# First full version of a two-layer graph-attention residual-norm kernel with hand-placed semaphores across five engines

A Trainium2 kernel in raw Bass, reviewed for correctness before it was run.

## The reference

~~~python
import numpy as np
import jax
import jax.numpy as jnp
def _softmax(x, axis=-1):
    return jax.nn.softmax(x, axis=axis)
def _gelu(x):
    return jax.nn.gelu(x, approximate=True)
def _silu(x):
    return jax.nn.silu(x)
def _sigmoid(x):
    return jax.nn.sigmoid(x)
def _layernorm(x, axis=-1, eps=1e-05):
    m = jnp.mean(x, axis=axis, keepdims=True)
    v = jnp.var(x, axis=axis, keepdims=True)
    return (x - m) / jnp.sqrt(v + eps)
def _scatter_add(tgt, idx, src, axis=0):
    return tgt.at[idx].add(src)
def _segment_sum(src, seg, n):
    return jax.ops.segment_sum(src, seg, n)
kernel_name = 'mk_adj_resnorm_d1_adj_r2_bd391c'
def setup_inputs(seed: int=0):
    np.random.seed(seed)
    _w = jnp.asarray
    def _rec_inputs():
        import jax
        import jax.numpy as jnp
        _gk = jax.random.key(seed)
        x = -0.0004039 + 1 * jax.random.normal(jax.random.fold_in(_gk, 1), (64, 128, 384), jnp.float32)
        _w = (1.0 + jnp.arange(128, dtype=jnp.float32)) ** (-0.5)
        _w = _w / _w.mean()
        _pij = jnp.clip(0.125 * _w[:, None] * _w[None, :], 0.0, 1.0)
        _a = jax.random.uniform(jax.random.fold_in(_gk, 2), (64, 128, 128)) < _pij
        _af = _a.astype(jnp.float32)
        adj = _af
        return (x, adj)
    x, adj = _rec_inputs()
    def _L0_gnn_setup():
        import jax, jax.numpy as jnp
        import numpy as np
        B, S, H, L = (32, 256, 384, 2)
        def _layer_norm(z, a, b, eps=0.001):
            mu = jnp.mean(z, axis=-1, keepdims=True)
            sigma = jnp.std(z, axis=-1, keepdims=True, ddof=1)
            return (z - mu) / (sigma + eps) * a + b
        key = jax.random.key(seed)
        ks = jax.random.split(key, 6)
        hidden_state = jax.random.normal(ks[0], (B, S, H), dtype=jnp.float32)
        adjacency_matrix = (jax.random.uniform(ks[1], (B, S, S)) < 0.2).astype(jnp.float32)
        W_left = 0.05 * jax.random.normal(ks[2], (L, H, H), dtype=jnp.float32)
        W_right = 0.05 * jax.random.normal(ks[3], (L, H, H), dtype=jnp.float32)
        W_lin = 0.05 * jax.random.normal(ks[4], (L, H, H), dtype=jnp.float32)
        b_lin = jnp.zeros((L, H), dtype=jnp.float32)
        ln_a = jnp.ones((L, H), dtype=jnp.float32)
        ln_b = jnp.zeros((L, H), dtype=jnp.float32)
        return {'hidden_state': hidden_state, 'adjacency_matrix': adjacency_matrix, 'W_left': W_left, 'W_right': W_right, 'W_lin': W_lin, 'b_lin': b_lin, 'ln_a': ln_a, 'ln_b': ln_b}
    _L0_gnn_all = _L0_gnn_setup()
    _L0_gnn_in = {k: v for k, v in _L0_gnn_all.items() if k in ('W_left', 'W_right', 'W_lin', 'b_lin', 'ln_a', 'ln_b')}
    del _L0_gnn_all
    return {'x': x, 'adj': adj, 'L0_gnn_W_left': _L0_gnn_in['W_left'], 'L0_gnn_W_right': _L0_gnn_in['W_right'], 'L0_gnn_W_lin': _L0_gnn_in['W_lin'], 'L0_gnn_b_lin': _L0_gnn_in['b_lin'], 'L0_gnn_ln_a': _L0_gnn_in['ln_a'], 'L0_gnn_ln_b': _L0_gnn_in['ln_b']}
def reference(x, adj, L0_gnn_W_left, L0_gnn_W_right, L0_gnn_W_lin, L0_gnn_b_lin, L0_gnn_ln_a, L0_gnn_ln_b):
    import jax
    import jax.numpy as jnp
    def _L0_gnn_ref(hidden_state, adjacency_matrix, W_left, W_right, W_lin, b_lin, ln_a, ln_b):
        import jax, jax.numpy as jnp
        import numpy as np
        B, S, H, L = (32, 256, 384, 2)
        def _layer_norm(z, a, b, eps=0.001):
            mu = jnp.mean(z, axis=-1, keepdims=True)
            sigma = jnp.std(z, axis=-1, keepdims=True, ddof=1)
            return (z - mu) / (sigma + eps) * a + b
        temper = float(np.sqrt(H))
        adj = adjacency_matrix
        adj_tri = jnp.triu(adj, k=1)
        diag_mask = jnp.triu(adj, k=0) - adj_tri
        h = hidden_state
        for l in range(L):
            m_left = jnp.einsum('bsh,oh->bso', h, W_left[l])
            m_right = jnp.einsum('bsh,oh->bso', h, W_right[l])
            u_left = jnp.einsum('bih,bjh->bij', h, m_left) / temper
            u_right = jnp.einsum('bih,bjh->bij', h, m_right) / temper
            u = u_left * adj_tri + u_left * diag_mask + u_right * jnp.swapaxes(adj_tri, 1, 2)
            delta_exp_u = jnp.exp(u) * adj
            attention = delta_exp_u / (jnp.sum(delta_exp_u, axis=2, keepdims=True) + 1e-10)
            h_lin = jnp.einsum('bsh,oh->bso', h, W_lin[l]) + b_lin[l]
            ctx = jnp.matmul(attention, h_lin)
            h = jax.nn.relu(_layer_norm(ctx, ln_a[l], ln_b[l]))
        return h
    x = _layernorm(x + _L0_gnn_ref(x, adj, L0_gnn_W_left, L0_gnn_W_right, L0_gnn_W_lin, L0_gnn_b_lin, L0_gnn_ln_a, L0_gnn_ln_b), axis=-1)
    return x
_drawn_inputs = setup_inputs
def setup_inputs(seed=0):
    import zlib
    import numpy as np
    out = dict(_drawn_inputs(seed))
    spreads = {'L0_gnn_b_lin': (0.0, 0.1), 'L0_gnn_ln_a': (1.0, 0.2), 'L0_gnn_ln_b': (0.0, 0.1)}
    factors = {}
    for name, (base, spread) in spreads.items():
        noise = np.random.default_rng([zlib.crc32(name.encode()), seed]).standard_normal(out[name].shape)
        drawn = base * np.exp(spread * noise) if base else spread * noise
        out[name] = jnp.asarray(drawn.astype(out[name].dtype))
    for name, factor in factors.items():
        out[name] = (out[name] * factor).astype(out[name].dtype)
    return out
~~~

## The kernel

A first version; none has passed the check yet.

The kernel runs both attention layers, the residual add and the final normalisation for 64 graphs, in sixteen groups of four, with two groups interleaved so that one unit's projections overlap the previous unit's softmax and context. Each fp32 product is built from float32r high and low pieces with three matmuls. Scores are kept transposed so that the exponentials feed the context matmul directly, and a column of ones yields the softmax denominator, which is folded into the layer norm. Weights are staged once through buffers that the main loop uses later.

~~~python
from contextlib import ExitStack
from math import sqrt
import concourse.bass as bass
from concourse import mybir
ALU = mybir.AluOpType
ACT = mybir.ActivationFunctionType
F32 = mybir.dt.float32
F32R = mybir.dt.float32r
P = 128
def gnn_resnorm_kernel(nc, x, adj, w_left, w_right, w_lin, b_lin, ln_a, ln_b, out):
    B, S, H = x.shape
    L = w_left.shape[0]
    G = 4
    KC = H // P
    NO = 2 * KC
    PAIRS = B // G // 2
    HV = H + 2
    assert S == P and L == 2 and B % (2 * G) == 0
    SCALE = 1.0 / sqrt(H)
    BESSEL = sqrt(H / (H - 1))
    x_g = x.rearrange("(g q) s h -> g s q h", q=G)
    adj_g = adj.rearrange("(g q) s t -> g s q t", q=G)
    out_g = out.rearrange("(g q) s h -> g s q h", q=G)
    with ExitStack() as ctx:
        def sb(name, shape, dt=F32):
            return ctx.enter_context(nc.sbuf_tensor(name, shape, dt))
        def sem(name):
            return ctx.enter_context(nc.semaphore(name))
        w_hi = [[sb(f"w{d}{l}_hi", [P, KC, H], F32R) for d in "LR"] for l in range(L)]
        w_lo = [[sb(f"w{d}{l}_lo", [P, KC, H], F32R) for d in "LR"] for l in range(L)]
        wlin_hi = [sb(f"wlinT{l}_hi", [P, KC, H], F32R) for l in range(L)]
        wlin_lo = [sb(f"wlinT{l}_lo", [P, KC, H], F32R) for l in range(L)]
        hT_hi = [sb(f"hT_hi{i}", [P, KC, G, P], F32R) for i in range(2)]
        hT_lo = [sb(f"hT_lo{i}", [P, KC, G, P], F32R) for i in range(2)]
        n_hi = sb("n_hi", [P, KC, G, 2, P], F32R)
        n_lo = sb("n_lo", [P, KC, G, 2, P], F32R)
        v_hi = [sb(f"v_hi{i}", [P, G, HV], F32R) for i in range(2)]
        v_lo = [sb(f"v_lo{i}", [P, G, HV], F32R) for i in range(2)]
        e_hi = sb("e_hi", [P, G, P], F32R)
        e_lo = sb("e_lo", [P, G, P], F32R)
        um = sb("um", [P, 2, 2, 2, P])
        ex = sb("ex", [P, 2, 2, P])
        vb = sb("vb", [P, 2, H])
        h_full = sb("h_full", [P, 2, G * P])
        adjT = [sb(f"adjT{s}", [P, G, P]) for s in range(2)]
        mask = [sb(f"mask{s}", [P, G, 2, P]) for s in range(2)]
        adj_in = [sb(f"adj_in{s}", [P, G, P]) for s in range(2)]
        x_in = [sb(f"x_in{s}", [P, G, H]) for s in range(2)]
        x_res = sb("x_res", [P, G, H])
        c_sb = [sb(f"c_sb{i}", [P, G, HV]) for i in range(2)]
        y_out = sb("y_out", [P, G, H])
        b_bc = sb("b_bc", [P, L, H])
        a1_bc = sb("a1_bc", [P, H])
        b1_bc = sb("b1_bc", [P, H])
        a0_col = sb("a0_col", [P, KC])
        b0_col = sb("b0_col", [P, KC])
        ident = sb("ident", [P, P])
        half = sb("half", [P, G])
        mhalf = sb("mhalf", [P, G])
        bn = sb("bn", [P, G, 6])
        mv = sb("mv", [P, G, 2])
        std = sb("std", [P, G])
        den = sb("den", [P, G])
        den2 = sb("den2", [P, G])
        gain = sb("gain", [P, G])
        shift = sb("shift", [P, G])
        fbn = sb("fbn", [P, G, 6])
        fmv = sb("fmv", [P, G, 2])
        fvar = sb("fvar", [P, G])
        rstd = sb("rstd", [P, G])
        def bank(name):
            return ctx.enter_context(nc.psum_tensor(name, [P, 512], F32))
        ps_v = [bank(f"ps_v{i}") for i in range(2)]
        ps_n = [bank(f"ps_n{i}") for i in range(2)]
        ps_u = [bank(f"ps_u{i}") for i in range(2)]
        ps_c = bank("ps_c")
        ps_t = bank("ps_t")
        d_x = [sem(f"d_x{s}") for s in range(2)]
        d_adj = [sem(f"d_adj{s}") for s in range(2)]
        d_xres = sem("d_xres")
        d_out = sem("d_out")
        d_w = [sem(f"d_w{i}") for i in range(3 * L)]
        d_small = sem("d_small")
        ident0 = sem("ident0")
        const_ready = sem("const_ready")
        pe_w = sem("pe_w")
        act_whi = sem("act_whi")
        dve_wlo = sem("dve_wlo")
        pe_t = sem("pe_t")
        pe_at = sem("pe_at")
        pe_v = sem("pe_v")
        pe_n = sem("pe_n")
        pe_u = sem("pe_u")
        pe_c = sem("pe_c")
        act_h = sem("act_h")
        act_thi = sem("act_thi")
        act_at = sem("act_at")
        act_vhi = sem("act_vhi")
        act_nhi = sem("act_nhi")
        act_exp = sem("act_exp")
        act_ehi = sem("act_ehi")
        act_c = sem("act_c")
        act_norm = sem("act_norm")
        dve_tlo = sem("dve_tlo")
        dve_vb = sem("dve_vb")
        dve_nlo = sem("dve_nlo")
        dve_um = sem("dve_um")
        dve_us = sem("dve_us")
        dve_bn = sem("dve_bn")
        dve_mv = sem("dve_mv")
        dve_den = sem("dve_den")
        dve_den2 = sem("dve_den2")
        dve_gain = sem("dve_gain")
        dve_shift = sem("dve_shift")
        dve_y = sem("dve_y")
        dve_fbn = sem("dve_fbn")
        dve_fmv = sem("dve_fmv")
        dve_fvar = sem("dve_fvar")
        dve_out = sem("dve_out")
        pool_vlo = sem("pool_vlo")
        pool_e = sem("pool_e")
        pool_elo = sem("pool_elo")
        pool_std = sem("pool_std")
        pool_rstd = sem("pool_rstd")
        pool_za = sem("pool_za")
        pool_z = sem("pool_z")
        pool_mask = sem("pool_mask")
        def need(eng, s, n):
            if not isinstance(n, int) or n > 0:
                eng.wait_ge(s, n)
        def run(eng, step):
            step(-1, 3, False, True, False, False)
            for u in range(4):
                step(0, u, True, True, u > 0, False)
            with eng.Fori(1, PAIRS - 1) as pair:
                for u in range(4):
                    step(pair, u, True, True, True, u < 2)
            for u in range(4):
                step(PAIRS - 1, u, True, u < 3, True, u < 2)
            step(PAIRS, 0, False, False, True, True)
            step(PAIRS, 1, False, False, False, True)
        block = ctx.enter_context(nc.Block())
        @block.sync
        def _(sp):
            w_src = [w_lin[0], w_left[0], w_right[0], w_lin[1], w_left[1], w_right[1]]
            stage = [c_sb[0][:, 0:3, 0:H], c_sb[1][:, 0:3, 0:H], y_out[:, 0:3, :], x_res[:, 0:3, :],
                     c_sb[1][:, 0:3, 0:H], y_out[:, 0:3, :]]
            def load_w(i):
                sp.dma_start(stage[i], w_src[i].rearrange("(c p) h -> p c h", p=P)).then_inc(d_w[i], 16)
            sp.dma_start(x_in[0][:, :, :], x_g[0]).then_inc(d_x[0], 16)
            load_w(0)
            load_w(1)
            load_w(2)
            sp.dma_start(adj_in[0][:, :, :], adj_g[0]).then_inc(d_adj[0], 16)
            sp.dma_start(b_bc[:, :, :], b_lin.rearrange("(o l) h -> o l h", o=1).to_broadcast([P, L, H]))\
                .then_inc(d_small, 16)
            with nc.allow_non_contiguous_dma(reason="384 words, once"):
                sp.dma_start(a0_col[:, :], ln_a[0].rearrange("(c p) -> p c", p=P)).then_inc(d_small, 16)
                sp.dma_start(b0_col[:, :], ln_b[0].rearrange("(c p) -> p c", p=P)).then_inc(d_small, 16)
            sp.dma_start(a1_bc[:, :], ln_a[1:2].to_broadcast([P, H])).then_inc(d_small, 16)
            sp.dma_start(b1_bc[:, :], ln_b[1:2].to_broadcast([P, H])).then_inc(d_small, 16)
            sp.dma_start(x_in[1][:, :, :], x_g[1]).then_inc(d_x[1], 16)
            sp.dma_start(adj_in[1][:, :, :], adj_g[1]).then_inc(d_adj[1], 16)
            load_w(3)
            sp.wait_ge(dve_wlo, 4)
            load_w(4)
            sp.wait_ge(dve_wlo, 5)
            load_w(5)
            def step(pair, u, this, after, before, before2):
                slot = u % 2
                if this and after and u == 0:
                    need(sp, pe_t, 3 * (4 * pair + 1))
                    sp.dma_start(x_in[0][:, :, :], x_g[2 * pair + 2]).then_inc(d_x[0], 16)
                    need(sp, pe_at, 2 * pair + 1)
                    need(sp, pool_mask, 2 * (2 * pair + 1))
                    sp.dma_start(adj_in[0][:, :, :], adj_g[2 * pair + 2]).then_inc(d_adj[0], 16)
                if before2:
                    need(sp, dve_y, 4 * (2 * (pair - 1) + slot + 1))
                if before2 and u == 0:
                    sp.dma_start(x_res[:, :, :], x_g[2 * pair - 1]).then_inc(d_xres, 16)
                if this and u == 1:
                    if isinstance(pair, int) and pair == 0:
                        sp.wait_ge(dve_wlo, 9)
                    sp.dma_start(x_res[:, :, :], x_g[2 * pair]).then_inc(d_xres, 16)
                if this and after and u == 0 or this and after and u == 1:
                    if u == 1:
                        need(sp, pe_t, 3 * (4 * pair + 2))
                        sp.dma_start(x_in[1][:, :, :], x_g[2 * pair + 3]).then_inc(d_x[1], 16)
                        need(sp, pe_at, 2 * pair + 2)
                        need(sp, pool_mask, 2 * (2 * pair + 2))
                        sp.dma_start(adj_in[1][:, :, :], adj_g[2 * pair + 3]).then_inc(d_adj[1], 16)
                if before2:
                    need(sp, dve_out, 4 * (2 * (pair - 1) + slot + 1))
                    sp.dma_start(out_g[2 * (pair - 1) + slot], y_out[:, :, :]).then_inc(d_out, 16)
            def last_pair(pair, u, this, after, before, before2):
                if isinstance(pair, int) and pair == PAIRS - 1:
                    if u == 0:
                        step(pair, 0, False, False, before, before2)
                    elif u == 1:
                        sp.wait_ge(dve_y, 4 * (2 * (pair - 1) + 2))
                        sp.dma_start(x_res[:, :, :], x_g[2 * pair]).then_inc(d_xres, 16)
                        sp.wait_ge(dve_out, 4 * (2 * (pair - 1) + 2))
                        sp.dma_start(out_g[2 * (pair - 1) + 1], y_out[:, :, :]).then_inc(d_out, 16)
                else:
                    step(pair, u, this, after, before, before2)
            run(sp, last_pair)
            sp.wait_ge(d_out, 16 * 2 * PAIRS)
        @block.tensor
        def _(pe):
            def product3(dst, parts, first, last):
                s_hi, s_lo, m_hi, m_lo = parts
                nc.tensor.matmul(dst, s_hi, m_hi, start=first, stop=False)
                nc.tensor.matmul(dst, s_hi, m_lo, start=False, stop=False)
                return nc.tensor.matmul(dst, s_lo, m_hi, start=False, stop=last)
            def wlin_transposes(l, stage):
                pe.wait_ge(d_w[3 * l], 16)
                for c in range(KC):
                    if l > 0 or c > 0:
                        pe.wait_ge(dve_wlo, 5 * l + c)
                    for o in range(KC):
                        last = nc.tensor.transpose(ps_c[:, o * P:(o + 1) * P],
                                                   stage[:, o, c * P:(c + 1) * P], ident[:, :])
                    last.then_inc(pe_w, 1)
            def step(pair, u, this, after, before, before2):
                k = 4 * pair + u
                layer, hb = u // 2, u % 2
                pb = (u + 1) % 2
                first_unit = isinstance(pair, int) and k == 0
                def values(q):
                    if q == 0:
                        need(pe, dve_tlo, 3 * (k + 1))
                    need(pe, dve_vb, 4 * k + q - 1)
                    for c in range(KC):
                        last = product3(ps_v[q % 2][:, 0:H],
                                        (hT_hi[hb][:, c, q, :], hT_lo[hb][:, c, q, :],
                                         wlin_hi[layer][:, c, :], wlin_lo[layer][:, c, :]),
                                        c == 0, c == KC - 1)
                    last.then_inc(pe_v, 1)
                def projection(o):
                    ch, side = divmod(o, 2)
                    need(pe, dve_nlo, 6 * k + o - 1)
                    for c in range(KC):
                        last = product3(ps_n[o % 2][:, :],
                                        (w_hi[layer][side][:, c, ch * P:(ch + 1) * P],
                                         w_lo[layer][side][:, c, ch * P:(ch + 1) * P],
                                         hT_hi[hb][:, c, :, :], hT_lo[hb][:, c, :, :]),
                                        c == 0, c == KC - 1)
                    last.then_inc(pe_n, 1)
                def scores(q):
                    if q == 0:
                        need(pe, dve_nlo, 6 * (k + 1))
                    if q % 2 == 0:
                        need(pe, dve_um, 2 * (k - 1) + q // 2 + 1)
                    for c in range(KC):
                        last = product3(ps_u[q // 2][:, (q % 2) * 256:(q % 2) * 256 + 256],
                                        (hT_hi[hb][:, c, q, :], hT_lo[hb][:, c, q, :],
                                         n_hi[:, c, q, :, :], n_lo[:, c, q, :, :]),
                                        c == 0, c == KC - 1)
                    if q % 2:
                        last.then_inc(pe_u, 1)
                def context(q):
                    need(pe, pool_elo, 2 * (k - 1) + q // 2 + 1)
                    need(pe, pool_vlo, 4 * (k - 1) + q + 1)
                    need(pe, act_vhi, 4 * (k - 1) + q + 1)
                    need(pe, act_c, 4 * (k - 1) + q)
                    product3(ps_c[:, 0:HV], (e_hi[:, q, :], e_lo[:, q, :], v_hi[pb][:, q, :],
                                             v_lo[pb][:, q, :]), True, True).then_inc(pe_c, 1)
                def transposes(c):
                    if u in (0, 3):
                        tp = pair + (u == 3)
                        src = x_in[pb]
                        if c == 0:
                            need(pe, d_x[pb], 16 * (tp + 1))
                    else:
                        src = c_sb[pb]
                        if c == 0:
                            need(pe, act_norm, 4 * k)
                    if c:
                        if u in (0, 3):
                            need(pe, dve_tlo, 3 * (k + 1) + c)
                        else:
                            need(pe, act_h, 3 * (2 * pair + u - 1) + c)
                    elif u == 0:
                        need(pe, act_at, 2 * pair + 1)
                    elif u == 1:
                        need(pe, act_at, 2 * pair + 2)
                    elif u == 2:
                        need(pe, act_h, 3 * (2 * pair + 1))
                    else:
                        need(pe, act_h, 3 * (2 * pair + 2))
                    for q in range(G):
                        last = nc.tensor.transpose(ps_t[:, q * P:(q + 1) * P],
                                                   src[:, q, c * P:(c + 1) * P], ident[:, :])
                    last.then_inc(pe_t, 1)
                def adj_transposes():
                    if u in (0, 3):
                        tp = pair + (u == 3)
                        need(pe, d_adj[pb], 16 * (tp + 1))
                        need(pe, dve_tlo, 3 * (k + 2))
                        for q in range(G):
                            last = nc.tensor.transpose(ps_t[:, q * P:(q + 1) * P],
                                                       adj_in[pb][:, q, :], ident[:, :])
                        last.then_inc(pe_at, 1)
                if first_unit:
                    pe.wait_ge(dve_wlo, 5)
                if this:
                    values(0)
                    values(1)
                    values(2)
                if before:
                    context(0)
                if this:
                    values(3)
                if before:
                    context(1)
                if this:
                    projection(0)
                if before:
                    context(2)
                if this:
                    projection(1)
                if before:
                    context(3)
                if this:
                    for o in range(2, NO):
                        projection(o)
                if first_unit:
                    wlin_transposes(1, x_res)
                for q in range(G):
                    if after and q < KC:
                        transposes(q)
                    if after and q == KC:
                        adj_transposes()
                    if this:
                        scores(q)
            pe.wait_ge(const_ready, 1)
            wlin_transposes(0, c_sb[0])
            run(pe, step)
        @block.scalar
        def _(act):
            def split_hi(piece_out, piece_in):
                nc.scalar.activation(piece_out, piece_in, ACT.Copy).then_inc(act_whi, 1)
            def wlin_hi_parts(l):
                for c in range(KC):
                    act.wait_ge(pe_w, KC * l + c + 1)
                    split_hi(wlin_hi[l][:, c, :], ps_c[:, 0:H])
            def w_hi_parts(l, stage):
                for side in range(2):
                    act.wait_ge(d_w[3 * l + 1 + side], 16)
                    split_hi(w_hi[l][side][:, :, :], stage[side])
            def step(pair, u, this, after, before, before2):
                k = 4 * pair + u
                hb, pb = u % 2, (u + 1) % 2
                first_unit = isinstance(pair, int) and k == 0
                def exponent(p):
                    need(act, dve_us, 2 * (k - 1) + p + 1)
                    nc.scalar.activation(ex[:, p], ex[:, p], ACT.Exp, scale=SCALE).then_inc(act_exp, 1)
                def e_high(p):
                    need(act, pool_e, 2 * (k - 1) + p + 1)
                    need(act, pe_c, 4 * (k - 2) + 2 * p + 2)
                    nc.scalar.activation(e_hi[:, 2 * p:2 * p + 2, :], ex[:, p], ACT.Copy)\
                        .then_inc(act_ehi, 1)
                def v_high(q):
                    need(act, dve_vb, 4 * k + q + 1)
                    need(act, pe_c, 4 * (k - 2) + q + 1)
                    nc.scalar.activation(v_hi[hb][:, q, 0:H], vb[:, q % 2, :], ACT.Copy)\
                        .then_inc(act_vhi, 1)
                def c_copy(q):
                    need(act, pe_c, 4 * (k - 1) + q + 1)
                    if u in (0, 3):
                        pass
                    nc.scalar.activation(c_sb[pb][:, q, :], ps_c[:, 0:HV], ACT.Copy).then_inc(act_c, 1)
                def n_high(o):
                    ch, side = divmod(o, 2)
                    need(act, pe_n, 6 * k + o + 1)
                    need(act, pe_u, 2 * k)
                    nc.scalar.activation(n_hi[:, ch, :, side, :],
                                         ps_n[o % 2][:, :].rearrange("p (q i) -> p q i", q=G),
                                         ACT.Copy).then_inc(act_nhi, 1)
                def normalize(q):
                    if q == 0:
                        need(act, dve_shift, k)
                    nc.scalar.activation(c_sb[pb][:, q, 0:H], c_sb[pb][:, q, 0:H], ACT.Identity,
                                         bias=shift[:, q:q + 1], scale=gain[:, q:q + 1])\
                        .then_inc(act_norm, 1)
                def h_high(c):
                    need(act, pe_t, 3 * (k + 1) + c + 1)
                    hi = hT_hi[pb][:, c, :, :]
                    if u in (0, 3):
                        nc.scalar.activation(hi, ps_t[:, :].rearrange("p (q i) -> p q i", q=G), ACT.Copy)\
                            .then_inc(act_thi, 1)
                        return
                    n = 3 * (2 * pair + u - 1) + c + 1
                    need(act, dve_tlo, 3 * (k + 1) + c - 1)
                    nc.scalar.activation(h_full[:, c % 2, :], ps_t[:, :], ACT.Relu,
                                         bias=b0_col[:, c:c + 1], scale=a0_col[:, c:c + 1])\
                        .then_inc(act_h, 1)
                    need(act, act_h, n)
                    nc.scalar.activation(hi, h_full[:, c % 2, :].rearrange("p (q i) -> p q i", q=G),
                                         ACT.Copy).then_inc(act_thi, 1)
                def adj_copy():
                    if u in (0, 3):
                        tp = pair + (u == 3)
                        need(act, pe_at, 2 * tp + pb + 1)
                        need(act, pool_e, 2 * k)
                        nc.scalar.activation(adjT[pb][:, :, :],
                                             ps_t[:, :].rearrange("p (q i) -> p q i", q=G), ACT.Copy)\
                            .then_inc(act_at, 1)
                if before:
                    exponent(0)
                if this:
                    v_high(0)
                if before:
                    e_high(0)
                    exponent(1)
                if this:
                    v_high(1)
                if before:
                    e_high(1)
                if this:
                    v_high(2)
                if before:
                    c_copy(0)
                if this:
                    v_high(3)
                if before:
                    c_copy(1)
                if this:
                    n_high(0)
                if before:
                    c_copy(2)
                if this:
                    n_high(1)
                if before:
                    c_copy(3)
                if this:
                    n_high(2)
                    n_high(3)
                if before:
                    for q in range(G):
                        normalize(q)
                if this:
                    n_high(4)
                    n_high(5)
                if first_unit:
                    wlin_hi_parts(1)
                    w_hi_parts(1, [c_sb[1][:, 0:KC, 0:H], y_out[:, 0:KC, :]])
                if after:
                    for c in range(KC):
                        h_high(c)
                    adj_copy()
            act.wait_ge(d_small, 16 * 5)
            wlin_hi_parts(0)
            w_hi_parts(0, [c_sb[1][:, 0:KC, 0:H], y_out[:, 0:KC, :]])
            run(act, step)
        @block.vector
        def _(dve):
            def split_lo(n, piece_out, whole, piece_hi):
                dve.wait_ge(act_whi, n)
                nc.vector.tensor_tensor(piece_out, whole, piece_hi.bitcast(F32), ALU.subtract)\
                    .then_inc(dve_wlo, 1)
            def weight_lo_parts(l, stage):
                for c in range(KC):
                    split_lo(5 * l + c + 1, wlin_lo[l][:, c, :], ps_c[:, 0:H], wlin_hi[l][:, c, :])
                for side in range(2):
                    split_lo(5 * l + 4 + side, w_lo[l][side][:, :, :], stage[side],
                             w_hi[l][side][:, :, :])
            def step(pair, u, this, after, before, before2):
                k = 4 * pair + u
                layer, hb = u // 2, u % 2
                pb = (u + 1) % 2
                first_unit = isinstance(pair, int) and k == 0
                j = 2 * (pair - 1) + u % 2
                def masked(p):
                    need(dve, pe_u, 2 * (k - 1) + p + 1)
                    if p == 0 and u in (1, 2):
                        need(dve, pool_mask, 2 * (2 * pair + u))
                    nc.vector.tensor_tensor(um[:, p].rearrange("p q s i -> p (q s i)"), ps_u[p][:, :],
                                            mask[pb][:, 2 * p:2 * p + 2].rearrange("p q s i -> p (q s i)"),
                                            ALU.mult).then_inc(dve_um, 1)
                    need(dve, dve_um, 2 * (k - 1) + p + 1)
                    need(dve, pool_elo, 2 * (k - 2) + p + 1)
                    nc.vector.tensor_tensor(ex[:, p], um[:, p, :, 0, :], um[:, p, :, 1, :],
                                            ALU.add).then_inc(dve_us, 1)
                def v_bias(q):
                    need(dve, pe_v, 4 * k + q + 1)
                    need(dve, pool_vlo, 4 * k + q - 1)
                    need(dve, act_vhi, 4 * k + q - 1)
                    nc.vector.tensor_tensor(vb[:, q % 2, :], ps_v[q % 2][:, 0:H], b_bc[:, layer, :],
                                            ALU.add).then_inc(dve_vb, 1)
                def n_low(o):
                    ch, side = divmod(o, 2)
                    need(dve, act_nhi, 6 * k + o + 1)
                    nc.vector.tensor_tensor(n_lo[:, ch, :, side, :],
                                            ps_n[o % 2][:, :].rearrange("p (q i) -> p q i", q=G),
                                            n_hi[:, ch, :, side, :].bitcast(F32),
                                            ALU.subtract).then_inc(dve_nlo, 1)
                def stats(q):
                    need(dve, act_c, 4 * (k - 1) + q + 1)
                    nc.vector.bn_stats(bn[:, q, :], c_sb[pb][:, q, 0:H]).then_inc(dve_bn, 1)
                def aggregate():
                    for q in range(G):
                        if q == 0:
                            need(dve, dve_bn, 4 * k)
                        nc.vector.bn_aggr(mv[:, q, :], bn[:, q, :]).then_inc(dve_mv, 1)
                    nc.vector.tensor_scalar(den[:, :], c_sb[pb][:, :, H], 1e-10, 1e-3, ALU.add, ALU.mult)\
                        .then_inc(dve_den, 1)
                def layernorm_scalars():
                    need(dve, pool_std, k)
                    need(dve, dve_den, k)
                    nc.vector.scalar_tensor_tensor(den2[:, :], std[:, :], BESSEL, den[:, :],
                                                   ALU.mult, ALU.add).then_inc(dve_den2, 1)
                    need(dve, dve_den2, k)
                    need(dve, act_norm, 4 * (k - 1))
                    nc.vector.reciprocal(gain[:, :], den2[:, :]).then_inc(dve_gain, 1)
                    need(dve, dve_gain, k)
                    nc.vector.scalar_tensor_tensor(shift[:, :], mv[:, :, 0], -1.0, gain[:, :],
                                                   ALU.mult, ALU.mult).then_inc(dve_shift, 1)
                def residual(q):
                    if q == 0:
                        need(dve, d_xres, 16 * (j + 1))
                    need(dve, pool_z, 4 * j + q + 1)
                    nc.vector.scalar_tensor_tensor(c_sb[hb][:, q, 0:H], c_sb[hb][:, q, 0:H], 0.0,
                                                   x_res[:, q, :], ALU.max, ALU.add).then_inc(dve_y, 1)
                    need(dve, dve_y, 4 * j + q + 1)
                    nc.vector.bn_stats(fbn[:, q, :], c_sb[hb][:, q, 0:H]).then_inc(dve_fbn, 1)
                def final_scalars():
                    need(dve, dve_fbn, 4 * (j + 1))
                    for q in range(G):
                        nc.vector.bn_aggr(fmv[:, q, :], fbn[:, q, :]).then_inc(dve_fmv, 1)
                    need(dve, dve_fmv, 4 * (j + 1))
                    nc.vector.tensor_scalar(fvar[:, :], fmv[:, :, 1], 1e-5, None, ALU.add)\
                        .then_inc(dve_fvar, 1)
                def final_apply(q):
                    if q == 0:
                        need(dve, pool_rstd, j + 1)
                        need(dve, d_out, 16 * j)
                    nc.vector.tensor_scalar(y_out[:, q, :], c_sb[hb][:, q, 0:H], fmv[:, q, 0:1],
                                            rstd[:, q:q + 1], ALU.subtract, ALU.mult)\
                        .then_inc(dve_out, 1)
                def h_low(c):
                    need(dve, act_thi, 3 * (k + 1) + c + 1)
                    src = ps_t[:, :] if u in (0, 3) else h_full[:, c % 2, :]
                    nc.vector.tensor_tensor(hT_lo[pb][:, c, :, :], src.rearrange("p (q i) -> p q i", q=G),
                                            hT_hi[pb][:, c, :, :].bitcast(F32),
                                            ALU.subtract).then_inc(dve_tlo, 1)
                if before:
                    masked(0)
                if this:
                    v_bias(0)
                if before:
                    masked(1)
                if this:
                    for q in range(1, G):
                        v_bias(q)
                if before:
                    stats(0)
                if this:
                    n_low(0)
                if before:
                    stats(1)
                    stats(2)
                if this:
                    n_low(1)
                if before:
                    stats(3)
                    aggregate()
                if this:
                    n_low(2)
                if before:
                    layernorm_scalars()
                if before2:
                    residual(0)
                if this:
                    n_low(3)
                if before2:
                    residual(1)
                    residual(2)
                if this:
                    n_low(4)
                if before2:
                    residual(3)
                    final_scalars()
                if this:
                    n_low(5)
                if before2:
                    final_apply(0)
                    final_apply(1)
                if first_unit:
                    weight_lo_parts(1, [c_sb[1][:, 0:KC, 0:H], y_out[:, 0:KC, :]])
                for c in range(KC):
                    if after:
                        h_low(c)
                if before2:
                    final_apply(2)
                    final_apply(3)
            nc.vector.memset(half[:, :], 0.5)
            nc.vector.memset(mhalf[:, :], -0.5)
            for i in range(2):
                nc.vector.memset(v_hi[i][:, :, H:HV].bitcast(F32), 1.0)
                last = nc.vector.memset(v_lo[i][:, :, H:HV].bitcast(F32), 0.0)
            last.then_inc(const_ready, 1)
            dve.wait_ge(d_small, 16 * 5)
            weight_lo_parts(0, [c_sb[1][:, 0:KC, 0:H], y_out[:, 0:KC, :]])
            run(dve, step)
        @block.gpsimd
        def _(pool):
            def step(pair, u, this, after, before, before2):
                k = 4 * pair + u
                hb, pb = u % 2, (u + 1) % 2
                j = 2 * (pair - 1) + u % 2
                i = 2 * pair + (u - 3) if u == 3 else 2 * pair - 1
                def times_adj(p):
                    need(pool, act_exp, 2 * (k - 1) + p + 1)
                    nc.gpsimd.tensor_tensor(ex[:, p], ex[:, p], adjT[pb][:, 2 * p:2 * p + 2, :], ALU.mult)\
                        .then_inc(pool_e, 1)
                def e_low(p):
                    need(pool, act_ehi, 2 * (k - 1) + p + 1)
                    need(pool, pe_c, 4 * (k - 2) + 2 * p + 2)
                    nc.gpsimd.tensor_tensor(e_lo[:, 2 * p:2 * p + 2, :], ex[:, p],
                                            e_hi[:, 2 * p:2 * p + 2, :].bitcast(F32), ALU.subtract)\
                        .then_inc(pool_elo, 1)
                def v_low(q):
                    need(pool, act_vhi, 4 * k + q + 1)
                    nc.gpsimd.tensor_tensor(v_lo[hb][:, q, 0:H], vb[:, q % 2, :],
                                            v_hi[hb][:, q, 0:H].bitcast(F32), ALU.subtract)\
                        .then_inc(pool_vlo, 1)
                if before:
                    times_adj(0)
                if this:
                    v_low(0)
                if before:
                    e_low(0)
                    times_adj(1)
                if this:
                    v_low(1)
                if before:
                    e_low(1)
                if this:
                    v_low(2)
                    v_low(3)
                if before:
                    need(pool, dve_mv, 4 * k)
                    nc.gpsimd.tensor_tensor(std[:, :], mv[:, :, 1], half[:, :], ALU.pow)\
                        .then_inc(pool_std, 1)
                if before and u in (0, 3):
                    for q in range(G):
                        need(pool, act_norm, 4 * (k - 1) + q + 1)
                        z = c_sb[pb][:, q, 0:H]
                        nc.gpsimd.tensor_tensor(z, z, a1_bc[:, :], ALU.mult).then_inc(pool_za, 1)
                        need(pool, pool_za, 4 * i + q + 1)
                        nc.gpsimd.tensor_tensor(z, z, b1_bc[:, :], ALU.add).then_inc(pool_z, 1)
                        if q == 0 and before2:
                            rstd_of(j)
                elif before2:
                    rstd_of(j)
                if after and u in (0, 3):
                    tp = pair + (u == 3)
                    need(pool, act_at, 2 * tp + pb + 1)
                    need(pool, dve_um, 2 * k)
                    nc.gpsimd.affine_select(out=mask[pb][:, :, 0, :], in_=adjT[pb][:, :, :],
                                            pattern=[[0, G], [-1, P]], compare_op=ALU.is_ge, fill=0.0,
                                            base=0, channel_multiplier=1).then_inc(pool_mask, 1)
                    nc.gpsimd.affine_select(out=mask[pb][:, :, 1, :], in_=adj_in[pb][:, :, :],
                                            pattern=[[0, G], [1, P]], compare_op=ALU.is_gt, fill=0.0,
                                            base=0, channel_multiplier=-1).then_inc(pool_mask, 1)
            def rstd_of(j):
                need(pool, dve_fvar, j + 1)
                nc.gpsimd.tensor_tensor(rstd[:, :], fvar[:, :], mhalf[:, :], ALU.pow).then_inc(pool_rstd, 1)
            nc.gpsimd.memset(ident[:, :], 0.0).then_inc(ident0, 1)
            pool.wait_ge(ident0, 1)
            nc.gpsimd.affine_select(out=ident[:, :], in_=ident[:, :], compare_op=ALU.not_equal, fill=1.0,
                                    base=0, pattern=[[-1, P]], channel_multiplier=1).then_inc(const_ready, 1)
            pool.wait_ge(const_ready, 2)
            pool.wait_ge(d_small, 16 * 5)
            run(pool, step)
_INS = ["x", "adj", "L0_gnn_W_left", "L0_gnn_W_right", "L0_gnn_W_lin", "L0_gnn_b_lin", "L0_gnn_ln_a",
        "L0_gnn_ln_b"]
def kernel(**inputs):
    import numpy as _np
    import concourse.bacc as _bacc
    from concourse import mybir as _mybir
    from concourse.bass_utils import run_bass_kernel_spmd as _run
    nc = _bacc.Bacc("TRN2", target_bir_lowering=False, num_devices=1)
    arrays, args = {}, []
    for name in _INS:
        a = _np.ascontiguousarray(inputs[name])
        arrays[f"in_{name}_dram"] = a
        args.append(nc.dram_tensor(f"in_{name}_dram", a.shape, _mybir.dt.from_np(a.dtype),
                                   kind="ExternalInput").ap())
    out_shape = tuple(inputs["x"].shape)
    args.append(nc.dram_tensor("out_0_dram", out_shape, _mybir.dt.float32, kind="ExternalOutput").ap())
    gnn_resnorm_kernel(nc, *args)
    r = _run(nc, [arrays], core_ids=[0])
    return r.results[0]["out_0_dram"]
~~~

## The check

The check is the build for the chip, then a run in the instruction-level simulator with its race detector on. The run must end, and the outputs must be finite and agree with the reference within bounds. The ways it can end:

A. it passes
B. a data race: two accesses to the same memory (SBUF, PSUM or DRAM) that nothing orders, a PSUM bank conflict among them
C. a semaphore race: a wait that different increments can meet, or an increment or clear that is not ordered with a wait and can change what the wait sees
D. deadlock or hang: instructions wait on each other for ever, whether the build finds the cycle, the simulator stops, or the run times out
E. NaN or inf turns up in an output or on the way
F. wrong values: finite, but they differ from the reference by more than the check allows
G. a read of memory that was never written or still holds another tile's data, or an access out of bounds
H. the build refuses the kernel: no space, an operand or instruction that the hardware rules do not allow, or a check of the builder such as low-precision accumulation
I. the chip stops the program with an error

## The review, before the run

**Start-up constants (least trusted).** `const_ready` has two producers on different engines.
- VectorE increments it after its memsets (`last.then_inc(const_ready, 1)`).
- GpSimd increments it after the `affine_select` that finishes `ident`.
- GpSimd waits for 2, which needs both. TensorE runs `pe.wait_ge(const_ready, 1)`, which either increment can meet.

TensorE then goes to `wlin_transposes(0, c_sb[0])`, which reads `ident[:, :]`. Its only other wait before the first of these transposes is `d_w[0]`, a DMA from the sync queue. `ident0` is waited on by GpSimd alone.

If the VectorE increment comes first, nothing orders the identity write before the transposes. The weight load queues behind a 786 KB `x` load, so the values would probably be right in practice. The ordering still rests on timing. The ones and zeros in `v_hi`/`v_lo` are safe, because later VectorE semaphores such as `dve_wlo` follow those memsets. The wait should be 2, or `ident` should have its own semaphore.

**Other semaphores.** All the rest have one producing engine or one DMA stream. `d_small` takes five DMAs and every waiter asks for 80, the full total. `d_x`, `d_adj`, `d_xres` and `d_out` never have two transfers in flight, since each reload waits on a consumer that waited for the previous one.

**Weight staging.** `load_w(4)` and `load_w(5)` reuse `c_sb[1]` and `y_out` after `dve_wlo` 4 and 5, the left and right splits of layer 0. `x_res` is reloaded after 9; layer 1's transposed pieces end at 8. Safe.

**PSUM.**
- `ps_v`: `4*k+q-1` is the bias add two tiles back.
- `ps_n`: `6*k+o-1` is the low split two tiles back, and ScalarE reads before VectorE through `act_nhi`.
- `ps_u`: `2*(k-1)+q//2+1` is the masked read of the prior unit. The second `start=True` in the bank comes after the first group is complete.
- `ps_c`: guarded by `act_c`.
- `ps_t`: guarded by `act_at`, `act_h` or `dve_tlo` according to `u`.
- Eight banks in all, and no overlapping readers found.

**SBUF reuse.**
- `h_full` at `c == 0` waits only for `3*(k+1)-1`, one short of the last reader. However, the `pe_t` wait follows TensorE's `values(0)`, which waited for `dve_tlo` `3*(k+1)`. Closed.
- `c_copy` has no wait for `final_apply`. Its `pe_c` wait descends from `dve_us`, issued after those VectorE reads. Closed.
- `v_hi`, `e_hi`, `mask`, `adjT`, `gain` and `rstd` each have a matching reader wait.

**Counts at the ends.** The `x_in` loads number 8 per slot, matching the last wait of `16*8`. Stores number 16, so `d_out` ends at 256 as waited. `x_res` loads 0 through 15 match `16*(j+1)`. Tracing ScalarE, VectorE, TensorE and GpSimd through one step finds no wait cycle.

**Maths.** Scores are `[j, i]`. The masks keep `j >= i` from `adjT` and `i > j` from `adj_in`, which matches the reference. The factor `1e-3*(D+1e-10)` and the Bessel factor reproduce the unnormalised layer norm. An empty row gives zero times 1e13, which is finite. The three-term products should stay close to fp32.

**Build.** SBUF is about 207,000 bytes per partition, under the roughly 208 KiB that the Trainium skill's SBUF page gives as usable. About 57 semaphores are used. Residual build risks are the float32r operands whose constant columns are written through `.bitcast(F32)`, and `ALU.pow` on GpSimd.

The open fault is the ambiguous wait. It should be reported as a semaphore race at that wait. A checker that models only memory would instead report the `ident` read against the GpSimd write.

A 8%, B 21%, C 55%, D 2%, E 1%, F 2%, G 1%, H 9%, I 1%.

Forecast: C

## The result

The version failed with a semaphore race.

~~~text
SemaphoreRace: PE (I-193) waits for semaphore $114 const_ready >= 1, which can be met by DVE (I-3669) (incremented it to 1) and also by Pool (I-4909) (incremented it to 2): on hardware the wait may pass after either.
~~~

## The repair

A later version passed the same check. Against the failing version:

~~~diff
--- before.py
+++ after.py
@@ -55,6 +55,7 @@
         a0_col = sb("a0_col", [P, KC])
         b0_col = sb("b0_col", [P, KC])
         ident = sb("ident", [P, P])
+        side_of = sb("side_of", [P, 2, P])
         half = sb("half", [P, G])
         mhalf = sb("mhalf", [P, G])
         bn = sb("bn", [P, G, 6])
@@ -82,7 +83,9 @@
         d_w = [sem(f"d_w{i}") for i in range(3 * L)]
         d_small = sem("d_small")
         ident0 = sem("ident0")
-        const_ready = sem("const_ready")
+        ident_ready = sem("ident_ready")
+        dve_const = sem("dve_const")
+        tri_ready = sem("tri_ready")
         pe_w = sem("pe_w")
         act_whi = sem("act_whi")
         dve_wlo = sem("dve_wlo")
@@ -171,9 +174,9 @@
                 if this and after and u == 0:
                     need(sp, pe_t, 3 * (4 * pair + 1))
                     sp.dma_start(x_in[0][:, :, :], x_g[2 * pair + 2]).then_inc(d_x[0], 16)
-                    need(sp, pe_at, 2 * pair + 1)
                     need(sp, pool_mask, 2 * (2 * pair + 1))
                     sp.dma_start(adj_in[0][:, :, :], adj_g[2 * pair + 2]).then_inc(d_adj[0], 16)
+                pair_at = pair if isinstance(pair, int) else sp.snap(2 * pair)
                 if before2:
                     need(sp, dve_y, 4 * (2 * (pair - 1) + slot + 1))
                 if before2 and u == 0:
@@ -181,12 +184,12 @@
                 if this and u == 1:
                     if isinstance(pair, int) and pair == 0:
                         sp.wait_ge(dve_wlo, 9)
-                    sp.dma_start(x_res[:, :, :], x_g[2 * pair]).then_inc(d_xres, 16)
+                    sp.dma_start(x_res[:, :, :], x_g[2 * pair if isinstance(pair, int) else pair_at])\
+                        .then_inc(d_xres, 16)
                 if this and after and u == 0 or this and after and u == 1:
                     if u == 1:
                         need(sp, pe_t, 3 * (4 * pair + 2))
                         sp.dma_start(x_in[1][:, :, :], x_g[2 * pair + 3]).then_inc(d_x[1], 16)
-                        need(sp, pe_at, 2 * pair + 2)
                         need(sp, pool_mask, 2 * (2 * pair + 2))
                         sp.dma_start(adj_in[1][:, :, :], adj_g[2 * pair + 3]).then_inc(d_adj[1], 16)
                 if before2:
@@ -333,7 +336,7 @@
                         adj_transposes()
                     if this:
                         scores(q)
-            pe.wait_ge(const_ready, 1)
+            pe.wait_ge(ident_ready, 1)
             wlin_transposes(0, c_sb[0])
             run(pe, step)
         @block.scalar
@@ -499,12 +502,12 @@
                     need(dve, act_c, 4 * (k - 1) + q + 1)
                     nc.vector.bn_stats(bn[:, q, :], c_sb[pb][:, q, 0:H]).then_inc(dve_bn, 1)
                 def aggregate():
-                    for q in range(G):
-                        if q == 0:
-                            need(dve, dve_bn, 4 * k)
-                        nc.vector.bn_aggr(mv[:, q, :], bn[:, q, :]).then_inc(dve_mv, 1)
+                    need(dve, dve_bn, 4 * k)
+                    need(dve, dve_den2, k - 1)
                     nc.vector.tensor_scalar(den[:, :], c_sb[pb][:, :, H], 1e-10, 1e-3, ALU.add, ALU.mult)\
                         .then_inc(dve_den, 1)
+                    for q in range(G):
+                        nc.vector.bn_aggr(mv[:, q, :], bn[:, q, :]).then_inc(dve_mv, 1)
                 def layernorm_scalars():
                     need(dve, pool_std, k)
                     need(dve, dve_den, k)
@@ -525,7 +528,6 @@
                     need(dve, dve_y, 4 * j + q + 1)
                     nc.vector.bn_stats(fbn[:, q, :], c_sb[hb][:, q, 0:H]).then_inc(dve_fbn, 1)
                 def final_scalars():
-                    need(dve, dve_fbn, 4 * (j + 1))
                     for q in range(G):
                         nc.vector.bn_aggr(fmv[:, q, :], fbn[:, q, :]).then_inc(dve_fmv, 1)
                     need(dve, dve_fmv, 4 * (j + 1))
@@ -580,10 +582,11 @@
                     n_low(4)
                 if before2:
                     residual(3)
-                    final_scalars()
+                    need(dve, dve_fbn, 4 * (j + 1))
                 if this:
                     n_low(5)
                 if before2:
+                    final_scalars()
                     final_apply(0)
                     final_apply(1)
                 if first_unit:
@@ -599,7 +602,7 @@
             for i in range(2):
                 nc.vector.memset(v_hi[i][:, :, H:HV].bitcast(F32), 1.0)
                 last = nc.vector.memset(v_lo[i][:, :, H:HV].bitcast(F32), 0.0)
-            last.then_inc(const_ready, 1)
+            last.then_inc(dve_const, 1)
             dve.wait_ge(d_small, 16 * 5)
             weight_lo_parts(0, [c_sb[1][:, 0:KC, 0:H], y_out[:, 0:KC, :]])
             run(dve, step)
@@ -658,20 +661,27 @@
                     tp = pair + (u == 3)
                     need(pool, act_at, 2 * tp + pb + 1)
                     need(pool, dve_um, 2 * k)
-                    nc.gpsimd.affine_select(out=mask[pb][:, :, 0, :], in_=adjT[pb][:, :, :],
-                                            pattern=[[0, G], [-1, P]], compare_op=ALU.is_ge, fill=0.0,
-                                            base=0, channel_multiplier=1).then_inc(pool_mask, 1)
-                    nc.gpsimd.affine_select(out=mask[pb][:, :, 1, :], in_=adj_in[pb][:, :, :],
-                                            pattern=[[0, G], [1, P]], compare_op=ALU.is_gt, fill=0.0,
-                                            base=0, channel_multiplier=-1).then_inc(pool_mask, 1)
+                    for side, a in enumerate((adjT[pb], adj_in[pb])):
+                        tri = side_of[:, side:side + 1, :].to_broadcast([P, G, P])
+                        nc.gpsimd.tensor_tensor(mask[pb][:, :, side, :], a[:, :, :], tri, ALU.mult)\
+                            .then_inc(pool_mask, 1)
             def rstd_of(j):
                 need(pool, dve_fvar, j + 1)
                 nc.gpsimd.tensor_tensor(rstd[:, :], fvar[:, :], mhalf[:, :], ALU.pow).then_inc(pool_rstd, 1)
             nc.gpsimd.memset(ident[:, :], 0.0).then_inc(ident0, 1)
             pool.wait_ge(ident0, 1)
             nc.gpsimd.affine_select(out=ident[:, :], in_=ident[:, :], compare_op=ALU.not_equal, fill=1.0,
-                                    base=0, pattern=[[-1, P]], channel_multiplier=1).then_inc(const_ready, 1)
-            pool.wait_ge(const_ready, 2)
+                                    base=0, pattern=[[-1, P]], channel_multiplier=1).then_inc(ident_ready, 1)
+            nc.gpsimd.memset(side_of[:, :, :], 1.0).then_inc(ident0, 1)
+            pool.wait_ge(ident0, 2)
+            nc.gpsimd.affine_select(out=side_of[:, 0, :], in_=side_of[:, 0, :], pattern=[[-1, P]],
+                                    compare_op=ALU.is_ge, fill=0.0, base=0, channel_multiplier=1)\
+                .then_inc(tri_ready, 1)
+            nc.gpsimd.affine_select(out=side_of[:, 1, :], in_=side_of[:, 1, :], pattern=[[1, P]],
+                                    compare_op=ALU.is_gt, fill=0.0, base=0, channel_multiplier=-1)\
+                .then_inc(tri_ready, 1)
+            pool.wait_ge(tri_ready, 2)
+            pool.wait_ge(dve_const, 1)
             pool.wait_ge(d_small, 16 * 5)
             run(pool, step)
 _INS = ["x", "adj", "L0_gnn_W_left", "L0_gnn_W_right", "L0_gnn_W_lin", "L0_gnn_b_lin", "L0_gnn_ln_a",
~~~

## Which parts matter

Each of these was run through the same check:

- only the part of the repair at lines 174 to 184 (from `need(sp, pe_at, 2 * pair + 1)`) of the failing version: failed with a semaphore race, as before
- only the part of the repair at lines 502 to 528 (from `for q in range(G):`) of the failing version: failed with a semaphore race, as before
- only the part of the repair at lines 583 to 587 (from `final_scalars()`) of the failing version: failed with a semaphore race, as before
- the repair without its part at lines 174 to 184 (from `need(sp, pe_at, 2 * pair + 1)`) of the failing version: passed the check
- the repair without its part at lines 502 to 528 (from `for q in range(G):`) of the failing version: passed the check
- the repair without its part at lines 583 to 587 (from `final_scalars()`) of the failing version: failed with a data race ("RaceCondition: Single-core race (core 0) / READ(fbn) without proper synchronization with prior op WRITE(fbn) which is DVE instruction #152, but this READ is only synchronized with DVE instructions through #151. / Prior Instruction I-4072 : DVE BNStats wait:S[dve_y]>=R[DVE_tmp_4067] out=[dt.float32@fbn_set+18:[[24, 128], [1, 6]]] in=[dt.float32@c_sb0_set+1158:[[1544, 128], [1, 384]]]  update:S[dve_fbn]++1")

## Why

**The fault.** One semaphore, `const_ready`, is incremented by two engines with no order between them.
- VectorE increments it after its memsets: `last.then_inc(const_ready, 1)`.
- GpSimd increments it on the `affine_select` that completes `ident`: `channel_multiplier=1).then_inc(const_ready, 1)`.

TensorE begins with `pe.wait_ge(const_ready, 1)`. What it needs is `ident`, because `wlin_transposes(0, c_sb[0])` passes `ident[:, :]` to every transpose. A threshold of 1 does not say whose increment arrived.

The message gives the order of the simulated run: DVE raised the count to 1 and Pool raised it to 2. In that run the increment that met the wait was VectorE's, which says nothing about `ident`. The Pool increment could equally have come first, so the checker reports that either can meet the wait.

No other wait covers the gap. TensorE's next wait is `pe.wait_ge(d_w[3 * l], 16)`, a DMA issued from the sync queue, which does not depend on GpSimd. `ident0` is awaited only by GpSimd. GpSimd's own `pool.wait_ge(const_ready, 2)` is not ambiguous in this way, since the count reaches 2 only after both increments.

**What removes it.** The repair splits the semaphore.
- GpSimd now increments `ident_ready`, and TensorE waits with `pe.wait_ge(ident_ready, 1)`. The only increment that can meet this wait is the one on the instruction that finishes `ident`.
- VectorE increments `dve_const`, and GpSimd waits with `pool.wait_ge(dve_const, 1)`. This keeps the memsets of `half` and `mhalf` ordered before GpSimd's `pow` instructions.

This is a cure and not a silencing, because the read of `ident` is now ordered after its write.

**What has nothing to do with it.**
- The part at lines 174 to 184 drops a `pe_at` wait and adds a snapped index. Alone it left the semaphore race, and the repair without it passed.
- The part at lines 502 to 528 reorders `aggregate`, adds a `dve_den2` wait and removes the `dve_fbn` wait from `final_scalars`. Alone it left the race, and the repair without it passed.
- The part at lines 583 to 587 puts the `dve_fbn` wait before `n_low(5)` and moves `final_scalars()` after it. Alone it left the race.

Leaving out that last part gave a data race on `fbn`, but this does not reveal a second fault in the failing version. The failing version waits inside `final_scalars`: `need(dve, dve_fbn, 4 * (j + 1))`. The part at 502 to 528 deletes that wait, and the part at 583 to 587 puts it back elsewhere. Applying only the deletion leaves `bn_aggr` reading `fbn` without a wait for the last `bn_stats`. As far as this wait goes, the two parts are one relocation. With 502 to 528 left out, the wait stands in both places and the kernel passes.

**What is not settled.** The semaphore split was not run alone. The mask rewrite with `side_of` and `tri_ready`, and the removal of the second `pe_at` wait, were not isolated either. Nothing in the message points at them, but no run shows that the old masks pass once the wait is mended.

A repair confined to this fault would be the split alone (not run). Changing TensorE's wait to 2 would also order the read (not run), and the checker's verdict on that form is not shown.

## On a chip

It could do harm: the engines synchronise only through semaphores, as the Trainium skill's architecture overview says, so the wait may pass on VectorE's increment and TensorE may transpose the layer 0 linear weights with an unfinished `ident`, giving wrong values for every graph. By the code, the transposes also wait for the first weight DMA, which probably gives GpSimd time to finish, but nothing orders the two and no chip run is shown.

## The review in hindsight

The review forecast C and named the exact wait and both increments the tool reported. The deciding step was listing the producers of `const_ready`, finding one on VectorE and one on GpSimd, and setting their total of 2 against TensorE's threshold of 1. It then checked that the only other wait before the transposes, `d_w[0]`, does not depend on GpSimd, and that `ident0` is awaited by GpSimd alone.

One of its two proposed remedies, a semaphore of its own for `ident`, is what the repair does. The other, a wait for 2, was not run.

Its statement that all other semaphores have one producing engine or one DMA stream fits the runs: with this semaphore split, the later version passed. The residual build doubts it listed, the `.bitcast(F32)` memsets and `ALU.pow` on GpSimd, remain in the version that passed. No real flaw stands out.

## What to carry to other kernels

For every semaphore, list the engines that increment it and compare the total with each wait's threshold. A wait below the total that the increment of either of two unordered engines can meet does not identify which increment met it, so give each producer its own semaphore or wait for both. Check start-up constants in this way too, and do not count a slow DMA wait as ordering against a different engine's write. When a wait is moved, keep its deletion and its re-insertion together: here the repair without the re-insertion failed with a data race on `fbn`.
